# A change to a kernel

A Trainium2 kernel in raw Bass. Each change is traced through the code before it is run; then its result is given, and at the end why.

## The inputs

From the reference program:

~~~python
kernel_name = 'mk_conv_preact_d2_conv_nchw256_140a3e'
~~~

The reference program's inputs, by name, type and shape:

~~~text
x: float32 [1, 256, 96, 96]
L0_conv_Wq: float32 [256, 256]
L0_conv_bq: float32 [256]
L0_conv_Wk: float32 [256, 256]
L0_conv_bk: float32 [256]
L0_conv_Wv: float32 [256, 256]
L0_conv_bv: float32 [256]
L1_conv_weight_matrix: float32 [2304, 256]
~~~

## The kernel

This version passes the check below. Parts that the changes do not touch are left out, as marked.

~~~python
from contextlib import ExitStack
import numpy as np
import concourse.bass as bass
from concourse import mybir
ALU = mybir.AluOpType
ACT = mybir.ActivationFunctionType
AX = mybir.AxisListType
F32 = mybir.dt.float32
F32R = mybir.dt.float32r
BF16 = mybir.dt.bfloat16
U16 = mybir.dt.uint16
P = 128
C, H, W = 256, 96, 96
HALVES = C // P
PIX = H * W
TILES = PIX // P
CHUNK = 512
CHUNKS = PIX // CHUNK
CT = CHUNK // P
PAIRS = CHUNKS // 2
VLEAD = CHUNKS - PAIRS - 1
GROUPS = 32
GC = C // GROUPS
MODS = 8
NB = 25
RC = 3 * P
RT = RC // P
RCH = PIX // RC
TRIPLES = MODS
MEMBERS = RCH // TRIPLES
ROUND = 2.0 ** 23
LOADS = 6
LOADW = PIX // LOADS
EXT_FIRST = 4
ACT_LOADS = (1, 2, 3, 4)
EPS = 1e-5
SBLK = 32
SK = 3 * SBLK
NK = 3 * HALVES
POS = 6
WT = 4
CR = 16
TR = CR // WT
CCH = H // CR
CW = CR * W
XR = CR + 2
VS = 3
YS = 20
def frequency_tables():
    def f32r(a):
        b = a.astype(np.float32).view(np.uint32).astype(np.uint64)
        b = (b + 0x7FF + ((b >> 12) & 1)) & 0xFFFFF000
        return b.astype(np.uint32).view(np.float32)
    def bf16_bits(a):
        b = a.astype(np.float32).view(np.uint32).astype(np.uint64)
        return ((b + 0x7FFF + ((b >> 16) & 1)) >> 16).astype(np.uint16)
    def bf16_value(bits):
        return (bits.astype(np.uint32) << 16).view(np.float32).astype(np.float64)
    def basis(n):
        a = 2 * np.pi * np.arange(n) / n
        return np.stack([np.ones(n), np.cos(a), np.sin(a), np.cos(2 * a), np.sin(2 * a)])
# ... lines 62 to 65 left out
    for part in range(3):
        bits = bf16_bits(rest)
        table[:, part, :NB] = bits
        rest = rest - bf16_value(bits)
    forward = np.ascontiguousarray(table.reshape(TILES, P, SK).transpose(1, 0, 2))
    def even(b):
        return np.stack([b[0], 2 * b[1], 2 * b[2], b[3], b[4]])
    def odd(b):
        z = np.zeros_like(b[0])
        return np.stack([z, z, z, -b[4], b[3]])
    eh, ew, oh, ow = even(bh), even(bw), odd(bh), odd(bw)
    prod = lambda a, b: np.einsum("ih,jw->ijhw", a, b).reshape(NB, PIX) / PIX
    inverse = np.zeros((SK, RCH, 2, RC), np.float32)
    for part, g in enumerate((prod(eh, ew) - prod(oh, ow), prod(eh, ow) + prod(oh, ew))):
        hi = f32r(g)
        lo = f32r(g - hi)
        for block, v in enumerate((hi, lo, hi)):
            inverse[block * SBLK:block * SBLK + NB, :, part, :] = v.reshape(NB, RCH, RC)
    return forward, np.ascontiguousarray(inverse)
def small_constants():
    out = np.zeros((P, 2 * P + SK), np.float32)
    out[:, :P] = np.eye(P)
    out[:, P:2 * P] = np.kron(np.eye(P // GC), np.full((GC, GC), 1.0 / GC))
    for a in range(3):
        for b in range(3):
            for r in range(NB):
                out[a * SBLK + r, 2 * P + b * SBLK + r] = 1.0
    return out
def past(value):
    return not isinstance(value, int) or value > 0
def peeled(eng, count, body):
    body(0, True)
    with eng.Fori(1, count) as i:
        body(i, False)
def alternating(eng, body, lo, hi):
    if lo == 0:
        body(0, 0, 0)
        body(1, 1, 0)
    if hi > max(lo, 1):
        with eng.Fori(max(lo, 1), hi) as j:
            body(2 * j, 0, j)
            body(2 * j + 1, 1, j)
def build(nc, x, wqT, bq, wvT, bv, wconv, forward, inverse, consts, out):
    ctx = ExitStack()
    with ctx:
        def sb(name, shape, dt=F32):
            return ctx.enter_context(nc.sbuf_tensor(name, shape, dt))
        def sem(name):
            return ctx.enter_context(nc.semaphore(name))
        value = sb("value", [P, HALVES, PIX])
        rstd = sb("rstd", [P, 2, HALVES])
        nbias = sb("nbias", [P, 2, HALVES])
        zeros = sb("zeros", [P, HALVES, W])
        front = ExitStack()
        def fb(name, shape, dt=F32):
            return front.enter_context(nc.sbuf_tensor(name, shape, dt))
        with nc.sbuf_tensor("xn", [P, HALVES, PIX], F32) as xn:
            pass
        u_w = sb("u_w", [P, NK, POS, 2, C], F32R)
        region_w = fb("region_w", [P, NK * 3 * C])
        fwd_words = TILES * SK // 2
        fwd_u16 = region_w[:, 0:fwd_words].bitcast(U16)
        fwd_sb = region_w[:, 0:fwd_words].bitcast(BF16)
        raw = region_w[:, 0:NK * 3 * C].rearrange("p (n r o) -> p n r o", n=NK, r=3)
        bq_rows = region_w[:, fwd_words:fwd_words + C]
        bq_rest = region_w[:, fwd_words + C:fwd_words + 2 * C]
# ... lines 132 to 137 left out
        wv_sb = scratch[:, 5120:5632].rearrange("p (a o) -> p a o", a=HALVES)
        table_ring = fb("table_ring", [SK, MEMBERS, 2, RC], F32R)
        sq_re = scratch[:, 0:HALVES * RC]
        sq_im = scratch[:, HALVES * RC:2 * HALVES * RC]
        fq = scratch[:, 2 * HALVES * RC:5 * HALVES * RC].rearrange("p (u a n) -> p u a n", u=MEMBERS, a=HALVES)
        x_ring = scratch[:, 5 * HALVES * RC:5 * HALVES * RC + 3 * RC].rearrange("p (u n) -> p u n", u=3)
        mask_rep = scratch[:, 5 * HALVES * RC + 3 * RC:5 * HALVES * RC + 4 * RC].rearrange(
            "p (d g k) -> p d g k", d=RT, k=MODS)
        w_sum = fb("w_sum", [P, 2, C])
        w_exact = fb("w_exact", [P, 4, C])
        class_max = fb("class_max", [P, MEMBERS, MODS, RT])
        column_max = fb("column_max", [P, MEMBERS * MODS, RT])
        wq_sb = fb("wq_sb", [P, HALVES, C])
        cst = fb("cst", [P, 2 * P + SK])
# ... lines 152 to 159 left out
        sums_x1 = stats[:, 1, RCH // 2:].rearrange("p (k n) s -> p k (n s)", k=3)
        shift = fb("shift", [P, 2])
        sums_x = fb("sums_x", [P, 3, len(ACT_LOADS)])
        mv = fb("mv", [P, HALVES, 2])
# ... lines 164 to 173 left out
        psum = ctx.enter_context(nc.psum_tensor("psum", [P, 8, CHUNK], F32))
# ... lines 175 to 179 left out
        small_ps = psum[:, 7]
        field_ps = psum[:, 0:4, 0:RC].rearrange("p (f a) n -> p f a n", f=2)
        query_ps = psum[:, 4:4 + RT, 0:C]
        mask_ps = psum[:, 7, 0:RC]
        s_x = [[sem(f"x_in{a}_{i}") for i in range(LOADS)] for a in range(HALVES)]
        s_cst, s_wv, s_bias, s_fwd, s_wq = (sem(n) for n in (
            "cst_in", "wv_in", "bias_in", "fwd_in", "wq_in"))
        s_table = [sem(f"table_in{u}") for u in range(MEMBERS)]
        s_xr = [sem(f"x_again{u}") for u in range(3)]
        dve_step = sem("dve_step")
# ... lines 190 to 196 left out
        s_shift, s_sums = sem("shift_ready"), sem("shifted_sums")
        s_shift1, s_sums1 = sem("shift_ready_layer1"), sem("shifted_sums_layer1")
        s_xn = [sem("xn_ready0"), sem("xn_ready1")]
        s_ext = sem("extrema_ready")
# ... lines 201 to 206 left out
        s_field, s_sq, s_pow, s_fq = (sem(n) for n in (
            "field_ready", "squares_ready", "power_ready", "fq_ready"))
        s_query, s_qmax = sem("query_ready"), sem("query_reduced")
        s_col, s_rep, s_mT = sem("column_max_step"), sem("mask_spread"), sem("mask_transposed")
        s_gain, s_x1, s_stat2 = sem("gained"), sem("x1_ready"), sem("x1_counted")
# ... lines 212 to 219 left out
        def weight(n, p):
            if p < 4:
                return w_exact[:, p]
            return raw[:, bass.ds(n, 1), (0, 2)[p - 4]].rearrange("p o c -> p (o c)")
        def weight_part(n, p, part):
            return u_w[:, bass.ds(n, 1), p, part].rearrange("p o c -> p (o c)")
        def member(i, j):
            return bass.ds((i + TRIPLES * j) * RC, RC)
        def transformed(p):
            return v_buf[:, p % 2].rearrange("p t (k w) -> p (t k) w", w=W)
        def split_part(p, part):
            return v_ring[:, p % VS, part, :, :, 1:W + 1].rearrange("p t k w -> p (t k) w")
        def product(p, m):
            return psum[:, (HALVES * p + m) % 6, 0:TR * W].rearrange("p (t w) -> p t w", w=W)
        @block.sync
        def _(sp):
# ... lines 236 to 246 left out
            for r in range(3):
                sp.dma_start(bq_rows[r * SBLK:r * SBLK + 1, :], bq.rearrange("(a n) -> a n", a=1)
                             ).then_inc(s_bias, 16)
            for n in range(NK):
                used = -(-(n + 1) * 3 * C // (CT * SK // 2))
                if used > CHUNKS:
                    sp.wait_ge(s_bq, 8)
                    sp.wait_ge(s_stack_ps, 1)
                sp.wait_ge(s_dft, min(used, CHUNKS))
                sp.dma_start(raw[:, n], wconv.rearrange("(a p) (s r o) -> a p s r o", p=P, s=3, r=3)[n // 3, :, n % 3]
                             ).then_inc(s_raw[used > CHUNKS], 16)
            def x_again(i, first):
                for n in range(MEMBERS * HALVES):
                    j, a = n // HALVES, n % HALVES
                    if past(6 * i + n - 2):
                        sp.wait_ge(s_x1, 6 * i + n - 2)
                    sp.dma_start(x_ring[:, n % 3], x[a * P:(a + 1) * P, member(i, j)]).then_inc(s_xr[n % 3], 16)
            sp.wait_ge(s_v, 2 * CHUNKS)
            peeled(sp, TRIPLES, x_again)
            with sp.Fori(0, CCH) as i:
                sp.wait_ge(s_y, YS * i + YS)
                sp.dma_start(out.rearrange("(a p) n -> p a n", p=P)[:, :, bass.ds(i * CW, CW)],
                             value[:, :, bass.ds(i * CW, CW)]).then_inc(s_stored, 16)
            sp.wait_ge(s_stored, 16 * CCH)
        @block.gpsimd
        def _(pool):
            def table(i, j):
                pool.dma_start(table_ring[:, j], inverse[:, bass.ds(i + TRIPLES * j, 1)].rearrange(
                    "k o f n -> k (o f) n")).then_inc(s_table[j], 16)
            pool.memset(bq_rows[0:SK, :], 0.0).then_inc(s_prep, 1)
            pool.memset(ones_b[:, :], 1.0).then_inc(s_prep, 1)
            pool.memset(bq_parts[:, :], 0.0).then_inc(s_prep, 1)
            pool.memset(zeros[:, :, :], 0.0).then_inc(s_zero, 1)
            for j in range(MEMBERS):
                table(0, j)
            pool.wait_ge(s_norm, 1)
# ... lines 283 to 285 left out
            def residual(i, j):
                for a in range(HALVES):
                    n = HALVES * j + a
                    pool.wait_ge(s_xr[n % 3], 16 * (2 * i + n // 3 + 1))
                    pool.wait_ge(s_gain, 6 * i + n + 1)
                    v = value[:, a, member(i, j)]
                    pool.tensor_tensor(v, v, x_ring[:, n % 3], ALU.add).then_inc(s_x1, 1)
            def weights_lo(n, j):
                for k, p in enumerate(((4, 5), (0, 1), (2, 3))[j]):
                    pool.wait_ge(s_whi, 6 * n + 2 * j + k + 1)
                    pool.tensor_tensor(weight_part(n, p, 1), weight(n, p), weight_part(n, p, 0).bitcast(F32),
                                       ALU.subtract).then_inc(s_wlo, 1)
            def triple(i, tables=True, before=True, unit=None):
                for j in range(MEMBERS):
                    if tables:
                        pool.wait_ge(s_field, 3 * i + j + 1)
                        table(i + 1, j)
                    if before:
                        residual(i - 1, j)
                    if unit is not None:
                        weights_lo(unit, j)
            pool.wait_ge(s_bias, 16 * 4)
            done = 0
            for part in range(3):
                rows = slice(part * SBLK, part * SBLK + 1)
                src = bq_rows if part == 0 else bq_rest
                pool.tensor_copy(bq_cast[:, :], src[0:SK, :]).then_inc(s_bq, 1)
                pool.wait_ge(s_bq, done + 1)
                pool.tensor_copy(bq_parts[rows, :], bq_cast[rows, :]).then_inc(s_bq, 1)
                pool.wait_ge(s_bq, done + 2)
                if part < 2:
                    pool.tensor_tensor(bq_rest[0:SK, :], src[0:SK, :], bq_cast[:, :], ALU.subtract).then_inc(s_bq, 1)
                    pool.wait_ge(s_bq, done + 3)
                done += 3
            triple(0, before=False, unit=0)
            with pool.Fori(1, NK) as i:
                triple(i, unit=i)
            with pool.Fori(NK, TRIPLES - 1) as i:
                triple(i)
            triple(TRIPLES - 1, tables=False)
            triple(TRIPLES, tables=False)
            pool.wait_ge(s_norm, 3)
            for col in (0, W + 1):
                pool.memset(v_ring[:, :, :, :, :, col:col + 1].rearrange("p s l t k c -> p (s l t k) c").bitcast(F32), 0.0
                            ).then_inc(s_zero, 1)
        @block.scalar
        def _(act):
            def std(n, lo, hi):
                act.wait_ge(s_var, n)
                act.activation(gn_t[:, 4, lo:hi], gn_t[:, 3, lo:hi], ACT.Sqrt).then_inc(s_std, 1)
            def normalise(i):
                v = xn[:, 1, i * LOADW:(i + 1) * LOADW]
                act.activation(v, v, ACT.Identity, bias=nbias[:, 0, 1:2], scale=rstd[:, 0, 1:2]).then_inc(s_xn[1], 1)
            def shifted_sums():
                act.wait_ge(s_shift, 1)
                for n, i in enumerate(ACT_LOADS):
                    act.wait_ge(s_x[1][i], 16)
                    for k, func in enumerate((ACT.Identity, ACT.Square)):
                        act.activation(value[:, k, n * LOADW:(n + 1) * LOADW], xn[:, 1, i * LOADW:(i + 1) * LOADW],
                                       func, bias=shift[:, 0:1], accum_out=sums_x[:, k, n:n + 1]).then_inc(s_sums, 1)
            def absolute(c, slot):
                act.activation(level[:, slot], xn[:, :, bass.ds(c * CHUNK, CHUNK)], ACT.Abs).then_inc(s_abs, 1)
            def levels(c, slot, j, copy=True):
                if past(c - 1):
                    act.wait_ge(s_above, c - 1)
                if past(c - 1):
                    absolute(c, slot)
                act.wait_ge(s_abs, c + 1)
                for a in range(HALVES):
                    act.activation(level[:, slot, a], level[:, slot, a], ACT.Relu, bias=qz[:, 4, a:a + 1],
                                   scale=qz[:, 3, a:a + 1]).then_inc(s_level, 1)
                if copy:
                    v_copy(j + (VLEAD - 1), slot)
            def v_copy(c, m, banks=v_ps):
                act.wait_ge(s_v, 2 * c + m + 1)
                act.activation(value[:, m, bass.ds(c * CHUNK, CHUNK)], banks[:, m],
                               ACT.Identity, bias=bv_sb[:, m:m + 1]).then_inc(s_vout, 1)
            std(1, 0, 1)
            shifted_sums()
            std(2, 1, 2)
            act.wait_ge(s_norm, 2)
            act.wait_ge(s_bias, 16 * 4)
            act.wait_ge(s_sums, 2 * len(ACT_LOADS))
            for i in range(LOADS):
                normalise(i)
                if 1 <= i <= LOADW // CHUNK:
                    for m in range(HALVES):
                        v_copy(i - 1, m, v_first_ps[i - 1])
            with act.Fori(LOADW // CHUNK, VLEAD) as c:
                v_copy(c, 0)
                v_copy(c, 1)
            act.wait_ge(s_xn[0], LOADS)
            absolute(0, 0)
            absolute(1, 1)
            act.wait_ge(s_qz, 2)
            alternating(act, lambda c, slot, j: levels(c, slot, j, copy=False), 0, 1)
            alternating(act, levels, 1, PAIRS)
            v_copy(CHUNKS - 2, 0)
            v_copy(CHUNKS - 2, 1)
            v_copy(CHUNKS - 1, 0)
            def squares(i, j):
                n = 3 * i + j
                act.wait_ge(s_field, n + 1)
                if past(n):
                    act.wait_ge(s_pow, n)
                if past(2 * n - 10):
                    act.wait_ge(s_sums1, 2 * n - 10)
                act.activation(sq_im.rearrange("p (a n) -> p a n", a=HALVES), field_ps[:, 1], ACT.Square
                               ).then_inc(s_sq, 1)
                if past(n):
                    act.wait_ge(s_fq, n)
                act.activation(sq_re.rearrange("p (a n) -> p a n", a=HALVES), field_ps[:, 0], ACT.Square
                               ).then_inc(s_sq, 1)
            def root(i, j):
                n = 3 * i + j
                act.wait_ge(s_pow, n + 1)
                if past(3 * n - 6):
                    act.wait_ge(s_query, 3 * n - 6)
                act.activation(fq[:, j].rearrange("p a n -> p (a n)"), sq_re, ACT.Sqrt).then_inc(s_fq, 1)
            def spread(i, j):
                act.wait_ge(s_col, 5 * i + 5)
                if past(3 * i + j):
                    act.wait_ge(s_mT, 3 * i + j)
                src = column_max.rearrange("p (k j) (d g) -> p j d g k", j=MEMBERS, g=1)[:, j]
                act.activation(mask_rep, src.broadcast_to([P, RT, P // MODS, MODS]), ACT.Copy).then_inc(s_rep, 1)
            def weights_hi(n, j):
                if j > 0:
                    act.wait_ge(s_wexact, 6 * n + 2 * j + 2)
                for p in ((4, 5), (0, 1), (2, 3))[j]:
                    act.activation(weight_part(n, p, 0), weight(n, p), ACT.Copy).then_inc(s_whi, 1)
            def x1_sums(i, j):
                if not past(i) and j == 0:
                    act.wait_ge(s_shift1, 1)
                act.wait_ge(s_x1, 6 * i + 2 * j + 2)
                if past(6 * i + 2 * j):
                    act.wait_ge(s_sums1, 6 * i + 2 * j)
                for k, func in enumerate((ACT.Identity, ACT.Square)):
                    act.activation(sq_im[:, k * RC:(k + 1) * RC], value[:, 1, member(i, j)], func, bias=shift[:, 1:2],
                                   accum_out=sums_x1[:, k, bass.ds(i + TRIPLES * j, 1)]).then_inc(s_sums1, 1)
            def triple(i, query=True, before=True, unit=None):
                for j in range(MEMBERS):
                    if query:
                        squares(i, j)
                    if before and j > 0:
                        spread(i - 1, j - 1)
                    elif before and past(i - 1):
                        spread(i - 2, MEMBERS - 1)
                    if isinstance(i, int) and i == 0 and j == 0:
                        v_copy(CHUNKS - 1, 1)
                    if query:
                        root(i, j)
                    if unit is not None:
                        weights_hi(unit, j)
                    if before and j == MEMBERS - 1:
                        x1_sums(i - 1, 0)
                    elif before and past(i - 1):
                        x1_sums(i - 2, j + 1)
            act.wait_ge(s_raw[0], 4 * 16)
            triple(0, before=False, unit=0)
            triple(1, unit=1)
            act.wait_ge(s_raw[1], 2 * 16)
            with act.Fori(2, NK) as i:
                triple(i, unit=i)
            with act.Fori(NK, TRIPLES) as i:
                triple(i)
            triple(TRIPLES, query=False)
            spread(TRIPLES - 1, MEMBERS - 1)
            x1_sums(TRIPLES - 1, 1)
            x1_sums(TRIPLES - 1, 2)
            std(3, 0, 2)
            act.wait_ge(s_norm, 3)
            act.wait_ge(s_zero, 3)
            def rows(c, lo, n, halves=(0, 1)):
                for k in halves:
                    src = value[:, k, bass.ds(c * CW + (lo - 1) * W, n * W)]
                    act.activation(xc[:, lo:lo + n, k, :], src.rearrange("p (h w) -> p h w", w=W), ACT.Identity,
                                   bias=nbias[:, 1, k:k + 1], scale=rstd[:, 1, k:k + 1]).then_inc(s_xc, 1)
            def next_rows(c, last=False):
                act.wait_ge(s_vt, POS * c)
                act.activation(xc[:, 0:2], xc[:, CR:XR], ACT.Copy).then_inc(s_halo, 1)
                act.wait_ge(s_halo, c + 1)
                if last:
                    act.activation(xc[:, XR - 1], zeros[:, :, :], ACT.Copy).then_inc(s_halo, 1)
                rows(c, 2, CR - 1 if last else CR)
            def hi(c, p, first=False):
                q = POS * c + p
                act.wait_ge(s_vt, q + 1)
                if not (first and p < VS):
                    act.wait_ge(s_m, 2 * q - 2 * VS + 2)
                act.activation(split_part(p, 0), transformed(p), ACT.Copy).then_inc(s_hi, 1)
            def copy_product(i, p, first):
                for m in range(HALVES):
                    act.wait_ge(s_m, 2 * (POS * i + p) + m + 1)
                    if p == 3 or not first:
                        act.wait_ge(s_y, YS * i + (8 if p == 3 else 0))
                    act.activation(odd_b[:, m], product(p, m), ACT.Copy).then_inc(s_e, 1)
            def conv_copies(i, first=False, before_last=False, last=False):
                for p in range(POS):
                    if p in (2, 4):
                        copy_product(i, p - 1, first)
                    if p < POS - 2:
                        hi(i, p + 2, first)
                    elif not last:
                        hi(i + 1, p + 2 - POS)
                    if p == 2 and not last:
                        next_rows(i + 1, before_last)
            act.activation(xc[:, 0], zeros[:, :, :], ACT.Copy).then_inc(s_halo, 1)
            rows(0, 1, XR - 1, (0,))
            hi(0, 0, True)
            hi(0, 1, True)
            conv_copies(0, first=True)
            with act.Fori(1, CCH - 2) as i:
                conv_copies(i)
            conv_copies(CCH - 2, before_last=True)
            conv_copies(CCH - 1, last=True)
        @block.tensor
        def _(pe):
            def group_sums(n, lo, hi):
                pe.wait_ge(s_gin, 2 * n + 1)
                pe.matmul(small_ps[:, 8 * n:8 * n + hi - lo], group_mean, mv[:, lo:hi, 0],
                          start=True, stop=True).then_inc(s_gps, 1)
                pe.wait_ge(s_gin, 2 * n + 2)
                pe.matmul(small_ps[:, 8 * n + 4:8 * n + 4 + hi - lo], group_mean, gn_t[:, 2, lo:hi],
                          start=True, stop=True).then_inc(s_gps, 1)
            def transposes(c, slot, j):
                if not past(c - 1):
                    v_half(j + VLEAD, slot)
                pe.wait_ge(s_quant, c + 1)
                if past(c - 1):
                    pe.wait_ge(s_qT, c - 1)
                for t in range(CT):
                    for a in range(HALVES):
                        last = pe.transpose(qT_ps[:, slot, t, a * P:(a + 1) * P],
                                            whole[:, slot, a, t * P:(t + 1) * P], ident_b[:, :])
                last.then_inc(s_T, 1)
                if past(c - 1):
                    v_half(j + VLEAD, slot)
                if past(c):
                    sums(c - 1, 1 - slot, start=isinstance(c, int) and c == 1)
            def sums(c, slot, start=False, stop=False):
                pe.wait_ge(s_qT, c + 1)
                for t in range(CT):
                    last = pe.matmul(sums_ps[0:SK, 0:C], fwd_sb[:, bass.ds((c * CT + t) * SK, SK)],
                                     qT[:, slot, t], start=start and t == 0, stop=stop and t == CT - 1)
                last.then_inc(s_dft, 1)
            def v_half(c, m):
                pe.wait_ge(s_vout, 2 * c + m - 1)
                for k in range(HALVES):
                    last = pe.matmul(v_ps[:, m], wv_sb[:, k, m * P:(m + 1) * P],
                                     xn[:, k, bass.ds(c * CHUNK, CHUNK)], start=k == 0, stop=k == HALVES - 1)
                last.then_inc(s_v, 1)
            pe.wait_ge(s_cst, 16)
            group_sums(0, 0, 1)
            def v_term(c, m, k):
                return pe.matmul(v_first_ps[c][:, m], wv_sb[:, k, m * P:(m + 1) * P],
                                 xn[:, k, c * CHUNK:(c + 1) * CHUNK], start=k == 0, stop=k == HALVES - 1)
# ... lines 542 to 552 left out
            pe.wait_ge(s_xn[1], -(-VLEAD * CHUNK // LOADW))
            with pe.Fori(LOADW // CHUNK, VLEAD) as c:
                v_half(c, 0)
                v_half(c, 1)
# ... lines 557 to 564 left out
            def fields(i, j):
                n = 3 * i + j
                pe.wait_ge(s_table[j], 16 * (i + 1))
                for part in (1, 0):
                    if past(2 * n - part):
                        pe.wait_ge(s_sq, 2 * n - part)
                    for a in range(HALVES):
                        last = pe.matmul(field_ps[:, part, a], stacked[:, a * P:(a + 1) * P],
                                         table_ring[:, j, part], start=True, stop=True)
                last.then_inc(s_field, 1)
            def query(i, j):
                n = 3 * i + j
                pe.wait_ge(s_fq, n + 1)
                for d in range(RT):
                    if past(3 * n + d - 2):
                        pe.wait_ge(s_qmax, 3 * n + d - 2)
                    for a in range(HALVES):
                        pe.matmul(query_ps[:, d], fq[:, j, a, d * P:(d + 1) * P], wq_sb[:, a, :],
                                  start=a == 0, stop=False)
                    pe.matmul(query_ps[:, d], ones_b[:, :], bq_parts[:, :], start=False, stop=True
                              ).then_inc(s_query, 1)
            def mask_transposes(i, j):
                pe.wait_ge(s_rep, 3 * i + j + 1)
                if past(6 * i + 2 * j):
                    pe.wait_ge(s_gain, 6 * i + 2 * j)
                for d in range(RT):
                    last = pe.transpose(mask_ps[:, d * P:(d + 1) * P],
                                        mask_rep[:, d].rearrange("p g k -> p (g k)"), ident)
                last.then_inc(s_mT, 1)
            def triple(i, last=False, before=True):
                for j in range(MEMBERS):
                    if j < MEMBERS - 1:
                        fields(i, j + 1)
                    elif not last:
                        fields(i + 1, 0)
                    if isinstance(i, int) and i == 0 and j == 0:
                        pe.wait_ge(s_vout, 2 * CHUNKS)
                    query(i, j)
                    if before:
                        mask_transposes(i - 1, j)
            pe.wait_ge(s_stack, 1)
# ... lines 606 to 608 left out
            pe.wait_ge(s_bq, 8)
            triple(0, before=False)
            triple(1)
            with pe.Fori(2, TRIPLES - 1) as i:
                triple(i)
            triple(TRIPLES - 1, last=True)
            for j in range(MEMBERS):
                mask_transposes(TRIPLES - 1, j)
            group_sums(2, 0, 2)
            def conv(i, first):
                for p in range(POS):
                    pe.wait_ge(s_lo, POS * i + p + 1)
                    for m in range(HALVES):
                        if p in (3, 5):
                            pe.wait_ge(s_sd, 8 * i + (3 if p == 3 else 7) + m)
                        elif p == 4:
                            pe.wait_ge(s_e, 4 * i + m + 1)
                        elif p == 0 and not first:
                            pe.wait_ge(s_e, 4 * i - 1 + m)
                        elif not first:
                            pe.wait_ge(s_y, YS * i - (3 if p == 1 else 1) + m)
                        for n in range(NK):
                            for j, (wl, vl) in enumerate(((0, 0), (0, 1), (1, 0))):
                                last = pe.matmul(product(p, m).rearrange("p t w -> p (t w)"),
                                                 u_w[:, n, p, wl, m * P:(m + 1) * P],
                                                 v_ring[:, p % VS, vl, :, n // 3, n % 3:n % 3 + W],
                                                 start=n == 0 and j == 0, stop=n == NK - 1 and j == 2)
                        last.then_inc(s_m, 1)
            pe.wait_ge(s_wlo, POS * NK)
            peeled(pe, CCH, conv)
        @block.vector
        def _(dve):
            steps = [0]
            def step(ins):
                steps[0] += 1
                ins.then_inc(dve_step, 1)
                dve.wait_ge(dve_step, steps[0])
# ... lines 646 to 670 left out
            def load_stats(a, i, at):
                dve.wait_ge(s_x[a][i], 16)
                for j in range(LOADW // CHUNK):
                    ins = dve.bn_stats(stats[:, a, at + j],
                                       xn[:, a, i * LOADW + j * CHUNK:i * LOADW + (j + 1) * CHUNK])
                return ins
            tuples = stats[:, 1].rearrange("p c (h s) -> p (c h) s", s=3)
            act_tuples = tuples[:, 12:12 + len(ACT_LOADS)]
            def act_stats(layer, sums, dst, count):
                step(dve.tensor_scalar(sums[:, 2], sums[:, 0], 1.0 / count, None, ALU.mult))
                dve.tensor_scalar(dst[:, :, 1], sums[:, 2], shift[:, layer:layer + 1], None, ALU.subtract
                                  ).then_inc(dve_step, 1)
                steps[0] += 1
                step(dve.scalar_tensor_tensor(sums[:, 2], sums[:, 2], -1.0, sums[:, 0], ALU.mult, ALU.mult))
                step(dve.tensor_tensor(dst[:, :, 2], sums[:, 1], sums[:, 2], ALU.add))
            def extrema_of(a, c):
                dve.wait_ge(s_xn[a], c + 1)
                for j, op in enumerate((ALU.max, ALU.min)):
                    dve.tensor_reduce(ext[:, j, bass.ds(c, 1)], xn[:, a, bass.ds(c * LOADW, LOADW)], AX.X, op,
                                      apply_absolute_value=True).then_inc(s_ext, 1)
            def level_scale(a):
                dve.wait_ge(s_ext, 2 * LOADS * (a + 1))
                z = [qz[:, j, a:a + 1] for j in range(6)]
                step(dve.tensor_reduce(z[0], ext[:, 0, 0:LOADS], AX.X, ALU.max))
                step(dve.tensor_reduce(z[1], ext[:, 1, 0:LOADS], AX.X, ALU.min))
                step(dve.tensor_tensor(z[2], z[0], z[1], ALU.subtract))
                step(dve.reciprocal(z[5], z[2]))
                step(dve.tensor_scalar(z[3], z[5], 255.0 * (1.0 + 2.0 ** -22), None, ALU.mult))
                dve.scalar_tensor_tensor(z[4], z[1], -1.0, z[3], ALU.mult, ALU.mult).then_inc(s_qz, 1)
            def flat(t):
                return t.rearrange("p a n -> p (a n)")
            def quantise(c, slot, j):
                dve.wait_ge(s_level, 2 * c + 2)
                if past(c - 1):
                    dve.wait_ge(s_T, c - 1)
                near, out_ = flat(nearest[:, slot]), flat(whole[:, slot])
                dve.tensor_scalar(near, flat(level[:, slot]), ROUND, -ROUND, ALU.add, ALU.add).then_inc(s_near, 1)
                dve.wait_ge(s_near, c + 1)
                dve.tensor_tensor(out_, flat(level[:, slot]), near, ALU.is_lt).then_inc(s_above, 1)
                if past(c):
                    copy_tiles(c - 1, 1 - slot)
                dve.wait_ge(s_above, c + 1)
                dve.tensor_tensor(out_, near, out_, ALU.subtract).then_inc(s_quant, 1)
            def copy_tiles(c, slot):
                dve.wait_ge(s_T, c + 1)
                if past(c - 1):
                    dve.wait_ge(s_dft, c - 1)
                dve.tensor_copy(qT[:, slot], qT_ps[:, slot]).then_inc(s_qT, 1)
# ... lines 719 to 724 left out
            step(load_stats(1, 0, 0))
            dve.tensor_scalar(shift[:, 0:1], stats[:, 1, 0, 1:2], -1.0, None, ALU.mult).then_inc(s_shift, 1)
            dve.tensor_copy(ident_b[:, :], ident).then_inc(s_ident, 1)
            dve.wait_ge(s_shift, 1)
            with dve.Fori(0, EXT_FIRST) as c:
                extrema_of(0, c)
            step(load_stats(1, LOADS - 1, LOADW // CHUNK))
            dve.wait_ge(s_sums, 2 * len(ACT_LOADS))
            act_stats(0, sums_x, act_tuples, LOADW)
            group_norm(0, 1, 1, 2, (len(ACT_LOADS) // 2 + 2 * (LOADW // CHUNK),))
            with dve.Fori(EXT_FIRST, LOADS) as c:
                extrema_of(0, c)
            level_scale(0)
            with dve.Fori(0, LOADS) as c:
                extrema_of(1, c)
            level_scale(1)
# ... lines 741 to 749 left out
            def power(c):
                dve.wait_ge(s_sq, 2 * c + 2)
                dve.tensor_tensor(sq_re, sq_re, sq_im, ALU.add).then_inc(s_pow, 1)
            def weights(n, part):
                g = [raw[:, bass.ds(n, 1), k].rearrange("p o c -> p (o c)") for k in range(3)]
                a, b = w_sum[:, 0], w_sum[:, 1]
                if part == 0:
                    if past(n):
                        dve.wait_ge(s_wexact, 6 * n)
                    dve.tensor_tensor(a, g[0], g[2], ALU.add).then_inc(s_wexact, 1)
                    dve.scalar_tensor_tensor(b, g[2], 4.0, g[0], ALU.mult, ALU.add).then_inc(s_wexact, 1)
                    return
                if part == 1:
                    dve.wait_ge(s_wexact, 6 * n + 2)
                    if past(n):
                        dve.wait_ge(s_wlo, 6 * n - 2)
                    dve.tensor_tensor(w_exact[:, 0], a, g[1], ALU.add).then_inc(s_wexact, 1)
                    dve.tensor_tensor(w_exact[:, 1], a, g[1], ALU.subtract).then_inc(s_wexact, 1)
                else:
                    if past(n):
                        dve.wait_ge(s_wlo, 6 * n)
                    for p, factor in ((2, 2.0), (3, -2.0)):
                        dve.scalar_tensor_tensor(w_exact[:, p], g[1], factor, b, ALU.mult, ALU.add
                                                 ).then_inc(s_wexact, 1)
            def query_max(i, j):
                n = 3 * i + j
                if past(5 * i):
                    dve.wait_ge(s_col, 5 * i)
                for d in range(RT):
                    dve.wait_ge(s_query, 3 * n + d + 1)
                    dve.tensor_reduce(class_max[:, j, :, d], query_ps[:, d].rearrange("p (c k) -> p k c", k=MODS),
                                      AX.X, ALU.max).then_inc(s_qmax, 1)
            def columns_of_two(i):
                dve.wait_ge(s_qmax, 9 * i + 9)
                if past(3 * i):
                    dve.wait_ge(s_rep, 3 * i)
                for lo, hi, src in ((1, MODS, slice(0, MODS - 1)), (0, 1, slice(MODS - 1, MODS))):
                    dve.tensor_tensor(column_max[:, lo:hi], class_max[:, 0, lo:hi], class_max[:, 1, src], ALU.max
                                      ).then_inc(s_col, 1)
            def columns_of_three(i):
                dve.wait_ge(s_col, 5 * i + 2)
                for lo, hi, src in ((2, MODS, slice(0, MODS - 2)), (0, 2, slice(MODS - 2, MODS))):
                    dve.tensor_tensor(column_max[:, lo:hi], column_max[:, lo:hi], class_max[:, 2, src], ALU.max
                                      ).then_inc(s_col, 1)
            def columns_again(i):
                dve.wait_ge(s_col, 5 * i + 4)
                copies = column_max[:, MODS:].rearrange("p (b s) d -> p b (s d)", b=MEMBERS - 1)
                dve.tensor_copy(copies, column_max[:, 0:MODS].rearrange("p (b s) d -> p b (s d)", b=1).broadcast_to(
                    [P, MEMBERS - 1, MODS * RT])).then_inc(s_col, 1)
            def gain(i, j, a):
                v = value[:, a, member(i, j)]
                dve.scalar_tensor_tensor(v, mask_ps, 1.0, v, ALU.add, ALU.mult).then_inc(s_gain, 1)
            def x1_stats(i, j):
                dve.wait_ge(s_x1, 6 * i + 2 * j + 1)
                dve.bn_stats(stats[:, 0, bass.ds(i + TRIPLES * j, 1)].rearrange("p o s -> p (o s)"),
                             value[:, 0, member(i, j)]).then_inc(s_stat2, 1)
                if not past(i) and j == 0:
                    dve.wait_ge(s_x1, 2)
                    first = gn_t[:, 0:3, :].rearrange("p a b -> p (a b)")
                    step(dve.bn_stats(first, value[:, 1, 0:RC]))
                    dve.tensor_scalar(shift[:, 1:2], first[:, 1:2], -1.0, None, ALU.mult
                                      ).then_inc(s_shift1, 1)
            def triple(i, query=True, last=False, before=True, unit=None, next_unit=None):
                for j in range(MEMBERS):
                    maxima = query and j == MEMBERS - 1
                    if query and not (last and maxima):
                        power(3 * i + j + 1)
                    if query:
                        query_max(i, j)
                    if before:
                        dve.wait_ge(s_mT, 3 * (i - 1) + j + 1)
                        gain(i - 1, j, 0)
                    if maxima:
                        columns_of_two(i)
                    if before:
                        gain(i - 1, j, 1)
                    if maxima:
                        columns_of_three(i)
                    if j == 0 and unit is not None:
                        weights(unit, 2)
                    elif maxima and next_unit is not None:
                        weights(next_unit, 0)
                    if maxima:
                        columns_again(i)
                    if maxima and next_unit is not None:
                        weights(next_unit, 1)
                    if before and j > 0:
                        x1_stats(i - 1, j - 1)
                    elif before and past(i - 1):
                        x1_stats(i - 2, MEMBERS - 1)
            step(dve.memset(tuples[:, 0:RCH, 0], float(RC)))
            power(0)
            dve.wait_ge(s_raw[0], 4 * 16)
            weights(0, 0)
            weights(0, 1)
            triple(0, before=False, unit=0, next_unit=1)
            triple(1, unit=1, next_unit=2)
            dve.wait_ge(s_raw[1], 2 * 16)
            with dve.Fori(2, NK - 1) as i:
                triple(i, unit=i, next_unit=i + 1)
            triple(NK - 1, unit=NK - 1)
            with dve.Fori(NK, TRIPLES - 1) as i:
                triple(i)
            triple(TRIPLES - 1, last=True)
            triple(TRIPLES, query=False)
            x1_stats(TRIPLES - 1, MEMBERS - 1)
            dve.wait_ge(s_shift1, 1)
            dve.wait_ge(s_sums1, 2 * RCH)
            act_stats(1, sums_x1, tuples[:, 0:RCH], RC)
            dve.wait_ge(s_stat2, RCH)
            group_norm(1, 2, 0, 2, (RCH, RCH // 2))
            def transform(c, p):
                d = [xc[:, j:j + WT * (TR - 1) + 1:WT].rearrange("p t k w -> p t (k w)") for j in range(6)]
                v, t1, t2 = v_buf[:, p % 2], t_buf[:, 0], t_buf[:, 1]
                steps = (2, 2, 4, 4, 5, 6)[p]
                first = isinstance(c, int) and c == 0
                if p == 0:
                    dve.wait_ge(s_xc, 2 * c + 1)
                if p in (0, 2, 4, 5) and not (first and p == 0):
                    dve.wait_ge(s_vt, POS * c + p)
                if p == 0:
                    dve.scalar_tensor_tensor(t1, d[2], -4.0, d[4], ALU.mult, ALU.add).then_inc(s_t, 1)
                    dve.scalar_tensor_tensor(t2, d[1], -4.0, d[3], ALU.mult, ALU.add).then_inc(s_t, 1)
                elif p == 2:
                    dve.tensor_tensor(t1, d[4], d[2], ALU.subtract).then_inc(s_t, 1)
                    dve.tensor_tensor(t2, d[3], d[1], ALU.subtract).then_inc(s_t, 1)
                elif p == 4:
                    dve.scalar_tensor_tensor(t1, d[2], -5.0, d[4], ALU.mult, ALU.add).then_inc(s_t, 1)
                elif p == 5:
                    dve.scalar_tensor_tensor(t2, d[3], -5.0, d[5], ALU.mult, ALU.add).then_inc(s_t, 1)
                dve.wait_ge(s_t, POS * c + steps)
                if not (first and p < 2):
                    dve.wait_ge(s_lo, POS * c + p - 1)
                if p == 0:
                    ins = dve.tensor_tensor(v, t1, t2, ALU.add)
                elif p == 1:
                    ins = dve.tensor_tensor(v, t1, t2, ALU.subtract)
                elif p in (2, 3):
                    ins = dve.scalar_tensor_tensor(v, t2, 2.0 if p == 2 else -2.0, t1, ALU.mult, ALU.add)
                else:
                    ins = dve.scalar_tensor_tensor(v, d[p - 4], 4.0, t1 if p == 4 else t2, ALU.mult, ALU.add)
                ins.then_inc(s_vt, 1)
            def split(c, p):
                dve.wait_ge(s_hi, POS * c + p + 1)
                dve.tensor_tensor(split_part(p, 1), transformed(p), split_part(p, 0).bitcast(F32), ALU.subtract
                                  ).then_inc(s_lo, 1)
            def out_rows(i, m, j, n=1):
                v = value[:, m, bass.ds(i * CW, CW)].rearrange("p (t j w) -> p j t w", j=WT, w=W)
                return v[:, j:j + 2 * n - 1:2]
            def add(i, m, j, term, factor):
                dst = out_rows(i, m, j).rearrange("p j t w -> p (j t) w")
                dve.scalar_tensor_tensor(dst, term, factor, dst, ALU.mult, ALU.add).then_inc(s_y, 1)
            def take(i, p, first=False):
                if p in (1, 3):
                    base = 8 * i + (0 if p == 1 else 4)
                    for m in range(HALVES):
                        dve.wait_ge(s_e, 4 * i + (p - 1) + m + 1)
                        if not (first and p == 1):
                            dve.wait_ge(s_y, YS * i + (0 if p == 1 else 8))
                        dve.tensor_tensor(sum_b[:, m], product(p - 1, m), odd_b[:, m], ALU.add
                                          ).then_inc(s_sd, 1)
# ... lines 911 to 914 left out
                if p == 1:
                    for m in range(HALVES):
                        dve.wait_ge(s_sd, base + m + 3)
                        for j, term in ((0, sum_b), (1, odd_b)):
                            for jj in (j, j + 2):
                                add(i, m, jj, term[:, m], -1.0 / 6.0)
                elif p == 3:
                    for m in range(HALVES):
                        dve.wait_ge(s_sd, base + m + 3)
# ... lines 924 to 926 left out
                        add(i, m, 3, odd_b[:, m], 8.0 / 24.0)
                elif p in (4, 5):
                    for m in range(HALVES):
                        dve.wait_ge(s_m, 2 * (POS * i + p) + m + 1)
                        dve.wait_ge(s_y, YS * i + 16)
                        add(i, m, 0 if p == 4 else 3, product(p, m), 0.25 if p == 4 else 1.0)
            def conv_steps(i, first=False, last=False):
                for p in range(POS):
                    if p < 3:
                        transform(i, p + 3)
                    elif not last:
                        transform(i + 1, p - 3)
                    if p == 0:
                        if not first:
                            take(i - 1, POS - 1)
                    else:
                        take(i, p - 1, first)
                    if p < POS - 2:
                        split(i, p + 2)
                    elif not last:
                        split(i + 1, p + 2 - POS)
            src = value[:, 1, 0:(XR - 1) * W]
            dve.wait_ge(s_norm, 3)
            step(dve.tensor_scalar(xc[:, 1:XR, 1, :], src.rearrange("p (h w) -> p h w", w=W), rstd[:, 1, 1:2],
# ... lines 951 to 956 left out
            conv_steps(0, first=True)
            with dve.Fori(1, CCH - 1) as i:
                conv_steps(i)
            conv_steps(CCH - 1, last=True)
            take(CCH - 1, POS - 1)
def kernel(x, L0_conv_Wq, L0_conv_bq, L0_conv_Wk, L0_conv_bk, L0_conv_Wv, L0_conv_bv, L1_conv_weight_matrix):
    import concourse.bacc as bacc
    from concourse.bass_utils import run_bass_kernel_spmd
    forward, inverse = frequency_tables()
# ... lines 966 to 979 left out
    aps = {n: nc.dram_tensor(n, a.shape, mybir.dt.from_np(a.dtype), kind="ExternalInput").ap()
           for n, a in arrays.items()}
    out = nc.dram_tensor("out", (C, PIX), F32, kind="ExternalOutput").ap()
# ... lines 983 to 986 left out
~~~

## The check

Each version is built for the chip and then run in the instruction-level simulator with its race detector on. The run must end, and the outputs must be finite and agree with the reference within bounds. A version can fail by a data race, a semaphore race, a deadlock, NaN or inf, wrong values, a read of memory that it has not written, or a refusal by the build. The simulator fills memory that was never written with NaN and refuses most reads of bytes that still belong to an earlier tile.

## Change 1, to the kernel above

~~~diff
--- before.py
+++ after.py
@@ -388,8 +388,6 @@
                 act.wait_ge(s_field, n + 1)
                 if past(n):
                     act.wait_ge(s_pow, n)
-                if past(2 * n - 10):
-                    act.wait_ge(s_sums1, 2 * n - 10)
                 act.activation(sq_im.rearrange("p (a n) -> p a n", a=HALVES), field_ps[:, 1], ACT.Square
                                ).then_inc(s_sq, 1)
                 if past(n):
@@ -401,6 +399,8 @@
                 act.wait_ge(s_pow, n + 1)
                 if past(3 * n - 6):
                     act.wait_ge(s_query, 3 * n - 6)
+                if past(2 * n - 10):
+                    act.wait_ge(s_sums1, 2 * n - 10)
                 act.activation(fq[:, j].rearrange("p a n -> p (a n)"), sq_re, ACT.Sqrt).then_inc(s_fq, 1)
             def spread(i, j):
                 act.wait_ge(s_col, 5 * i + 5)
@@ -417,10 +417,11 @@
                 if not past(i) and j == 0:
                     act.wait_ge(s_shift1, 1)
                 act.wait_ge(s_x1, 6 * i + 2 * j + 2)
+                act.wait_ge(s_query, 9 * i + 3 * j + 12)
                 if past(6 * i + 2 * j):
                     act.wait_ge(s_sums1, 6 * i + 2 * j)
                 for k, func in enumerate((ACT.Identity, ACT.Square)):
-                    act.activation(sq_im[:, k * RC:(k + 1) * RC], value[:, 1, member(i, j)], func, bias=shift[:, 1:2],
+                    act.activation(fq[:, j, k], value[:, 1, member(i, j)], func, bias=shift[:, 1:2],
                                    accum_out=sums_x1[:, k, bass.ds(i + TRIPLES * j, 1)]).then_inc(s_sums1, 1)
             def triple(i, query=True, before=True, unit=None):
                 for j in range(MEMBERS):
@@ -432,14 +433,12 @@
                         spread(i - 2, MEMBERS - 1)
                     if isinstance(i, int) and i == 0 and j == 0:
                         v_copy(CHUNKS - 1, 1)
+                    if before and past(i - 1):
+                        x1_sums(i - 2, j)
                     if query:
                         root(i, j)
                     if unit is not None:
                         weights_hi(unit, j)
-                    if before and j == MEMBERS - 1:
-                        x1_sums(i - 1, 0)
-                    elif before and past(i - 1):
-                        x1_sums(i - 2, j + 1)
             act.wait_ge(s_raw[0], 4 * 16)
             triple(0, before=False, unit=0)
             triple(1, unit=1)
@@ -450,8 +449,8 @@
                 triple(i)
             triple(TRIPLES, query=False)
             spread(TRIPLES - 1, MEMBERS - 1)
-            x1_sums(TRIPLES - 1, 1)
-            x1_sums(TRIPLES - 1, 2)
+            for j in range(MEMBERS):
+                x1_sums(TRIPLES - 1, j)
             std(3, 0, 2)
             act.wait_ge(s_norm, 3)
             act.wait_ge(s_zero, 3)
~~~

### Trace

1. The diff, hunk by hunk.
 - `squares`: the wait `s_sums1 >= 2n-10` before the write of `sq_im` is removed.
 - `root`: the same wait is added before the write of `fq[:, j]`.
 - `x1_sums`: `act.wait_ge(s_query, 9 * i + 3 * j + 12)` is added, and the discarded main output moves from `sq_im[:, k * RC:(k + 1) * RC]` to `fq[:, j, k]`.
 - ScalarE `triple`: the tail calls `x1_sums(i-1, 0)` and `x1_sums(i-2, j+1)` are removed, and `x1_sums(i-2, j)` is put before `root(i, j)`.
 - Epilogue: `x1_sums(TRIPLES-1, 1)` and `(…, 2)` become a loop over j = 0, 1, 2.

2. Constants. PIX = 96*96 = 9216, RC = 384, RT = 3, RCH = 24, TRIPLES = 8, MEMBERS = 3. There are thus 24 (i, j) pairs, n = 3i + j from 0 to 23.

3. Removed wait in `squares`. Does anything else still write `sq_im` as scratch? In the new code `x1_sums` writes only `fq[:, j, k]` as scratch. The remaining reader of `sq_im` is `dve.tensor_tensor(sq_re, sq_re, sq_im, ALU.add).then_inc(s_pow, 1)`, and `act.wait_ge(s_pow, n)` before the `sq_im` write means powers 0 to n-1 are finished. That closes the removal.

4. New operand `fq[:, j, k]`. `fq` is `"p (u a n) -> p u a n"` with u = MEMBERS = 3 and a = HALVES = 2, so the slice is [128, 384] fp32 in SBUF. The input `value[:, 1, member(i, j)]` is also 384 wide. ScalarE may write SBUF, so the operand is legal. The two k values fill the two halves of slot j and do not overlap.

5. Can the scratch write meet a PE read of slot j? Query n issues 3 increments, one per d, `.then_inc(s_query, 1)` on the matmul that stops each group. After query n the count is 3n + 3. The new wait of 9i + 3j + 12 equals 3(3i + j + 3) + 3, the end of query(i+1, j). In `triple(i)` the call is `x1_sums(i-2, j)`, so the wait is for query(i-1, j), the last reader of slot j before `root(i, j)`. First trip, i = 2, j = 0: `x1_sums(0, 0)` waits for 12, which is query n = 3 finished. A middle trip, i = 5, j = 1: `x1_sums(3, 1)` waits for 42, query n = 13. No read of the old contents is left, so this side is ordered.

6. Can `root` overwrite slot j before the scratch write has ended? At root n, the calls made so far number 3(i-2) + j + 1 = n - 5, and each adds 2 to `s_sums1`, giving 2n - 10. The added wait asks for exactly that. At n = 6 it asks for 2, with one call made; at n = 23 it asks for 36, with 18 calls made. For n of 0 to 5 `past(2n-10)` is false, and no call has been made. The wait is both sufficient and reachable; query n then reads through `s_fq`, after the root.

7. Do the moved calls stall in the loop? `x1_sums(0, 0)` in `triple(2)` needs `s_shift1`, which DVE raises in `x1_stats(0, 0)` during its `triple(1)` at j = 1. It also needs `s_x1 >= 2`, from the pool's `residual(0, 0)` in its `triple(1)`. That residual needs `s_gain`, from `gain(0, 0, a)` in DVE's `triple(1)`, which needs `s_mT` after `spread(0, 0)`, issued by ScalarE at `triple(1)`, j = 1. All of these come from trips before ScalarE's `triple(2)`, or depend only on work already issued. The query asked for, query(1, 0), needs `root(1, 0)`, also earlier. No cycle appears in the loop.

8. The wait inside `x1_sums`, `s_sums1 >= 6i + 2j`, is twice the number of previous calls, 3i + j. The new calling order is (0,0), (0,1), (0,2), (1,0) and so on, so the count still matches.

9. Trips after the queries run out. ScalarE's `triple(TRIPLES, query=False)` is i = 8 and calls `x1_sums(6, j)`: the waits are 54 + 3j + 12 = 66, 69, 72. The epilogue then calls `x1_sums(7, j)`: 63 + 3j + 12 = 75, 78, 81. How high can `s_query` go? On PE, `query` is called in `triple(0)`, `triple(1)`, the Fori from 2 to TRIPLES - 1, and `triple(TRIPLES - 1, last=True)`: i = 0 to 7, three members each, three increments each, 72 in all. After these PE runs only `mask_transposes(TRIPLES - 1, j)`, `group_sums(2, 0, 2)` and `conv`; none increments `s_query`.

10. Could omitted lines raise the count past 72? The omitted parts of PE's printed stream lie before `triple(0)`. An increment there would also shift DVE's `dve.wait_ge(s_query, 3 * n + d + 1)`, which is sized for a count that starts at 0 and would then read `query_ps` before its matmul. The printed lines therefore give a top of 72. The wait for 75 stands for query(8, 0), which does not exist.

11. What follows from the wait for 75. ScalarE executes its queue in order, so it stays there. `x1_sums(7, 0)` never issues and `s_sums1` stops at 2 * 21 = 42. DVE holds at `dve.wait_ge(s_sums1, 2 * RCH)`, which is 48. `s_norm` does not reach 3, the pool holds there, PE holds in `group_sums(2, 0, 2)` or before it, and SP waits for `s_y`. The wait does not depend on timing.

12. Weighing. The buffer reuse itself is ordered on both sides (steps 5 and 6), and no race or illegal operand was found. The one fault is the unguarded query count in the last three `x1_sums` calls: 75 against a maximum of 72. It is met on every schedule, before any output is stored. The forecast is a hang.

Verdict before the run: it deadlocks (chance of passing: 2 in 100).

### Result

The version failed with a data race.

~~~text
RaceCondition: Single-core race (core 0)
WRITE(shift) without proper synchronization with prior op READ(shift) which is Activation instruction #143, but this WRITE is only synchronized with Activation instructions through #135.
Prior Instruction I-805 : ACT Activation out=[dt.float32@scratch_set+1920:[[5632, 128], [1, 384]], dt.float32@stats_set:R[Activation_tmp_803][[288, 128], [1, 1]]] in=[dt.float32@value_set:R[Activation_tmp_790][[18432, 128], [1, 384]], dt.float32@shift_set+1:[[2, 128], [1, 1]], 1, 0] func=ActivationFunctionType.Square  update:S[shifted_sums_layer1]++1
Current Instruction I-2928 : DVE TensorScalarPtr wait:S[dve_step]>=37 out=[dt.float32@shift_set+1:[[2, 128], [1, 1]]] in=[dt.float32@gn_t_set+1:[[16, 128], [1, 1]], -1] op0=AluOpType.mult reverse0=False op1=AluOpType.bypass reverse1=False apply_transpose=False is_tensor_scalar_addr=False is_scalar_tensor_tensor=False is_tensor_tensor_scan=False negate_second_output=False  update:S[shift_ready_layer1]++1
~~~

## Trying a fix

The message pairs the Square read of `shift[:, 1:2]` (Activation #143, I-805) with DVE's write I-2928, which raises `shift_ready_layer1`. The change made unit (0, 0) run as `x1_sums(i - 2, j)` inside `act.Fori(2, NK)`. There `i - 2` is no Python int, so `past` returns True and `if not past(i) and j == 0` emits no `s_shift1` wait. Step 7 assumed that wait exists. Formerly `triple(1)` passed the integer 0. One wait before the loop covers every later read. The fault of steps 9 to 11 remains behind it: `x1_sums(7, j)` asks for 75 of at most 72 queries. Moving the query wait to `triple` ends at 72, which already covers all three slots for the epilogue.

~~~diff
--- before.py
+++ after.py
@@ -415,8 +415,5 @@
                     act.activation(weight_part(n, p, 0), weight(n, p), ACT.Copy).then_inc(s_whi, 1)
             def x1_sums(i, j):
-                if not past(i) and j == 0:
-                    act.wait_ge(s_shift1, 1)
                 act.wait_ge(s_x1, 6 * i + 2 * j + 2)
-                act.wait_ge(s_query, 9 * i + 3 * j + 12)
                 if past(6 * i + 2 * j):
                     act.wait_ge(s_sums1, 6 * i + 2 * j)
@@ -435,4 +432,5 @@
                         v_copy(CHUNKS - 1, 1)
                     if before and past(i - 1):
+                        act.wait_ge(s_query, 9 * i + 3 * j - 6)
                         x1_sums(i - 2, j)
                     if query:
@@ -444,4 +442,5 @@
             triple(1, unit=1)
             act.wait_ge(s_raw[1], 2 * 16)
+            act.wait_ge(s_shift1, 1)
             with act.Fori(2, NK) as i:
                 triple(i, unit=i)
~~~

The new `s_shift1` wait precedes all reads of layer 1's shift and follows `triple(1)`, which supplies everything DVE needs to raise it. In `triple` the query wait keeps its values, from 12 at i = 2 to 72 at i = 8; `x1_sums(7, j)` needs no more. The risk is a further hazard on the reused `fq` slots that the race hid, but the root, query and `s_sums1` waits order both sides. A pass is likely. Chance of passing: 90 in 100.

The patched version passed the check.

The patched version passed; it was not run on a chip. The patch cures the fault and keeps the reuse of `fq`. In it `squares(2, 0)` and `spread(0, 2)` wait for `s_shift1` too, as they did before the change. No run showed the hang of steps 9 to 11, and neither wait was tested alone.

## Why change 1 failed

The rule is in `past`: a wait behind `not past(i)` is built only when i is a Python int of at most 0. Before the change the integer call in `triple(1)` built it, and ScalarE's program order protected the later loop reads. The other waits ahead of unit (0, 0) do not follow DVE's write of `shift`. The Trainium skill's architecture page says engines synchronise only through semaphores, so a chip could use an unwritten bias (not run).

The trace in hindsight. Step 7 went wrong. It said that `x1_sums(0, 0)` in `triple(2)` "needs `s_shift1`", assuming the wait was emitted, and asked only whether it could be met. Evaluating `not past(i)` with the index of `with act.Fori(2, NK) as i:` would have shown it absent: `past` starts with `not isinstance(value, int)`.

Step 7's remark that the inputs come from earlier trips is also no ordering. DVE issues `power(5)` at the start of its j = 1 part of `triple(1)`, before `x1_stats(0, 0)` at that part's end, so `squares(2, 0)` can pass without the shift. Step 12's "no race" falls with it, and so does its "The one fault": the missing wait is a second fault.

Steps 9 to 11 recount correctly: 75 against 72 would hang, but the race is met first. The patched version has that wait removed from the epilogue: its last query wait, in `triple(TRIPLES, query=False)`, asks for 72.

To carry over. When a call that emits a wait only for an integer index, as through `past`, is moved between unrolled code and a Fori, evaluate the guard with the new kind of index and confirm that the first-trip wait is still built, there or ahead of the first call that needs it.
